# A change to a kernel

A Trainium2 kernel in raw Bass. Each change is traced through the code before it is run; then its result is given, and at the end why.

## The inputs

From the reference program:

~~~python
kernel_name = 'mk_sandwich_d1_jaxref_r8_98fb61'
~~~

The reference program's inputs, by name, type and shape:

~~~text
L0_attn_x: float32 [1, 2048, 128]
L0_attn_W_hg: float32 [256, 128]
L0_attn_W_out: float32 [128, 128]
L0_ffn_wqkv: float32 [2, 128, 1536]
L0_ffn_q_scale: float32 [2, 64]
L0_ffn_k_scale: float32 [2, 64]
L0_ffn_wo: float32 [2, 512, 128]
L0_ffn_ln_g: float32 [2, 128]
L0_ffn_ln_b: float32 [2, 128]
L0_ffn_w1: float32 [2, 128, 682]
L0_ffn_b1: float32 [2, 682]
L0_ffn_w2: float32 [2, 341, 128]
L0_ffn_b2: float32 [2, 128]
~~~

## The kernel

This version passes the check below. Parts that the changes do not touch are left out, as marked.

~~~python
from contextlib import ExitStack
import numpy as np
import concourse.bass as bass
from concourse import mybir
F32 = mybir.dt.float32
F32R = mybir.dt.float32r
BF16 = mybir.dt.bfloat16
I32 = mybir.dt.int32
ALU = mybir.AluOpType
ACT = mybir.ActivationFunctionType
AX = mybir.AxisListType
P = 128
DIM = 128
N = 2048
HEADS, DH, WINDOW = 8, 64, 64
INNER = HEADS * DH
PAIRS = HEADS // 2
HID = int(DIM * 4 * 2 / 3)
DEPTH = 2
TILES = N // P
GT = 4
GROUPS = TILES // GT
GTOK = GT * P
LAST = DEPTH * GROUPS
# ... lines 25 to 41 left out
    both = lambda a, b: np.concatenate([a, b], axis=1)
# ... lines 43 to 45 left out
def constant_block():
# ... lines 47 to 49 left out
    first = band & (c >= WINDOW)
    m = lambda ok: np.where(ok, 0.0, MASKED)
    return np.concatenate([np.eye(P), m(band), m(first)], axis=1).astype(np.float32)
def sandwich_kernel(nc, x, w_hg_t, w_out_t, wqkv, wo, ln_g, ln_b, w1, b1, w2, b2,
                    tables, head_scales, consts, out):
    ctx = ExitStack()
    with ctx:
        def sb(name, shape, dt=F32):
# ... lines 58 to 70 stand in the diff
        mask_bf = [sb(f"mask_bf{i}", [P, GT * P], BF16) for i in range(2)]
        zeros = sb("zeros", [P, P])
# ... lines 73 to 75 left out
        wqkv_raw = [sb(f"wqkv_raw{l}", [P, 3 * INNER]) for l in range(DEPTH)]
        wqkv_hi = [sb(f"wqkv_hi{l}", [P, 3 * INNER], F32R) for l in range(DEPTH)]
        w1_raw = [sb(f"w1_raw{l}", [P, 2 * HID]) for l in range(DEPTH)]
        w1_hi = [sb(f"w1_hi{l}", [P, 2 * HID], F32R) for l in range(DEPTH)]
        wqkv_lo = [sb(f"wqkv_lo{l}", [P, 3 * INNER], F32R) for l in range(DEPTH)]
        w1_lo = [sb(f"w1_lo{l}", [P, 2 * HID], F32R) for l in range(DEPTH)]
        wo_sb = [sb(f"wo_sb{l}", [P, 4, DIM]) for l in range(DEPTH)]
        w2_sb = [sb(f"w2_sb{l}", [P, 3, DIM]) for l in range(DEPTH)]
        lngb = [sb(f"lngb{l}", [P, 2]) for l in range(DEPTH)]
        b1_sb = [sb(f"b1_sb{l}", [P, 6]) for l in range(DEPTH)]
# ... lines 86 to 91 stand in the diff
        sig_gate = sb("sig_gate", [P, GTOK])
        sig_hidden = sb("sig_hidden", [P, GTOK])
# ... lines 94 to 101 stand in the diff
        ss = sb("ss", [P, 2 * HEADS])
        rn = sb("rn", [P, 2 * HEADS + GT])
        nw_x, nw_t = sb("nw_x", [P, TILES + GT]), sb("nw_t", [P, TILES + GT])
        floored = sb("floored", [P, 2 * HEADS + GT])
        minus_half = sb("minus_half", [P, 2 * HEADS])
        eps = sb("eps", [P, TILES])
        mix_floored = sb("mix_floored", [P, TILES + GT])
        dev = sb("dev", [P, TILES + GT])
# ... lines 110 to 134 left out
        shift = sb("shift", [P, TILES])
        bank = [ctx.enter_context(nc.psum_tensor(f"bank{i}", [P, 512], F32)) for i in range(4)]
        upper = ctx.enter_context(nc.psum_tensor("upper", [P, 4, 512], F32))
        bank += [upper[:, i, :] for i in range(4)]
        mix_out = upper
# ... lines 140 to 142 left out
        misc_bank = bank[7]
# ... lines 144 to 146 left out
        ht_bank, h2t_bank = bank[3], bank[4]
        y_bank = bank[3]
        init_done = sem("init_done")
        consts_in, w_mix_in, w_ffn_in = sem("consts_in"), sem("w_mix_in"), sem("w_ffn_in")
# ... lines 151 to 170 stand in the diff
        q_done, k_done, v_done = sem("q_done"), sem("k_done"), sem("v_done")
        q_rot, k_rot, squared, rn_ready = sem("q_rot"), sem("k_rot"), sem("squared"), sem("rn_ready")
# ... lines 173 to 180 left out
        wo_done, xa_ready = sem("wo_done"), sem("xa_ready")
        h2_in, carry_in, h2_ready = sem("h2_in"), sem("carry_in"), sem("h2_ready")
        h2t_done, h2t_saved, h2_split = sem("h2t_done"), sem("h2t_saved"), sem("h2_split")
# ... lines 184 to 190 stand in the diff
        block = ctx.enter_context(nc.Block())
        def need(eng, s, value):
            if isinstance(value, int) and value <= 0:
                return
            eng.wait_ge(s, value)
            if eng.engine == mybir.EngineType.SP and not isinstance(value, int):
                settle(eng)
        def settle(eng):
            eng.sem_inc(settled[eng.engine.name], 1)
# ... lines 200 to 210 left out
        def passes(eng, body, steps=None):
# ... lines 212 to 225 left out
        class Steps:
            def __init__(self, eng, s):
                self.eng, self.sem, self.base, self.n = eng, s, 0, 0
            def mark(self, ins):
                ins.then_inc(self.sem, 1)
                self.n += 1
            def catch_up(self):
                self.eng.wait_ge(self.sem, self.base + self.n)
            def link(self, ins):
                self.mark(ins)
                self.catch_up()
# ... lines 237 to 246 left out
        PIECES = 5
        @block.sync
        def _(sp):
            for g in range(GROUPS):
                sp.dma_start(x_in[:, GT * g:GT * g + GT, :], by_group(x)[g]).then_inc(x_in_done[g], 16)
# ... lines 252 to 254 left out
            for l in range(DEPTH):
                sp.dma_start(wqkv_raw[l][:, :], wqkv[l]).then_inc(w_big_in[l], 16)
                sp.dma_start(w1_raw[l][:, :], w1[l]).then_inc(w_big_in[l], 16)
            sp.dma_start(tab_raw[:, :, :], tables[0]).then_inc(tab_in, 16)
            sp.dma_start(head_scale[:, :], head_scales[0:1].broadcast_to([P, TABW])).then_inc(tab_in, 16)
            for l in range(DEPTH):
                sp.dma_start(wo_sb[l][:, :, :], wo[l].rearrange("(c p) d -> p c d", p=P)).then_inc(w_ffn_in, 16)
                sp.dma_start(w2_sb[l][:, 0:2, :], w2[l][0:256].rearrange("(c p) d -> p c d", p=P)).then_inc(w_ffn_in, 16)
                sp.dma_start(w2_sb[l][0:TAIL, 2, :], w2[l][256:HID]).then_inc(w_ffn_in, 16)
# ... lines 264 to 266 left out
                for part in range(2):
                    for c, (c0, cn) in enumerate(CHUNKS):
# ... lines 269 to 291 stand in the diff
                sp.dma_start(h2[0:1, :, 64:128], x_attn[P - 1:P, 0:GT, 64:128]).then_inc(h2_in, 16)
                sp.dma_start(h2[:, :, 0:64], x_attn[:, 1:GT + 1, 0:64]).then_inc(h2_in, 16)
                sp.dma_start(h2[1:113, :, 64:128], x_attn[0:112, 1:GT + 1, 64:128]).then_inc(h2_in, 16)
                sp.dma_start(h2[113:128, :, 64:128], x_attn[112:127, 1:GT + 1, 64:128]).then_inc(h2_in, 16)
            def load_carry(F):
                need(sp, h2_in, 64 * (F + 1))
                ends = isinstance(F, int) and F % GROUPS == GROUPS - 1
# ... lines 299 to 343 stand in the diff
                        sp.dma_start(v_mid[cur.slot][0:64, :], v_tok[(cur.slot - 1) % GT][64:128, :]).then_inc(v_mid_in[cur.slot], 16)
                        sp.dma_start(v_mid[cur.slot][64:128, :], v_tok[cur.slot][0:64, :]).then_inc(v_mid_in[cur.slot], 16)
                    if ffn:
# ... lines 347 to 361 stand in the diff
            pool.memset(k_t[:, :, 0:WINDOW], 0.0).then_inc(k_carried, 1)
            pool.memset(v_tok[GT - 1][:, :], 0.0).then_inc(init_done, 1)
# ... lines 364 to 368 left out
            pool.tensor_tensor(w_hg_lo[:, :], w_hg_raw[:, :], w_hg_hi[:, :].bitcast(F32), ALU.subtract).then_inc(w_mix_split, 1)
            def low_part(l, n, done):
# ... lines 371 to 381 stand in the diff
                pool.tensor_tensor(group_tiles(x_in, g), group_tiles(x_in, g), group_tiles(normed, g), ALU.add).then_inc(x1_ready, 1)
            def scale_table(G, j):
                pool.wait_ge(tab_in, 32 * (G + 1))
                pool.tensor_tensor(tab[:, j, :], tab_raw[:, j, :], head_scale[:, :], ALU.mult).then_inc(tab_ready, 1)
# ... lines 386 to 401 stand in the diff
                pool.tensor_scalar(floored[:, 0:2 * HEADS], ss[:, :], NORM_FLOOR, None, ALU.max).then_inc(ss_floored, 1)
                pool.wait_ge(ss_floored, t + 1)
                pool.tensor_tensor(rn[:, 0:2 * HEADS], floored[:, 0:2 * HEADS], minus_half[:, :], ALU.pow).then_inc(rn_ready, 1)
            def deviation_roots(n, variance_in, floored_in, done):
                pool.wait_ge(variance_in, n)
                pool.tensor_tensor(floored[:, 2 * HEADS:], mean_var[:, 0:GT, 1], eps[:, 0:GT], ALU.add).then_inc(floored_in, 1)
                pool.wait_ge(floored_in, n)
                pool.tensor_tensor(rn[:, 2 * HEADS:], floored[:, 2 * HEADS:], minus_half[:, 0:GT], ALU.pow).then_inc(done, 1)
            pool.wait_ge(init_done, 5)
            def body(G, layer):
                number = isinstance(G, int)
                for j in range(GT):
                    cur = At(G, j, 0, layer)
                    t = cur.t
                    if cur.valid:
# ... lines 417 to 419 left out
                        pool.tensor_tensor(rot[cur.par][:, :, 0:32], rot_cos[:, :, 0:32], rot_sin[:, :, 32:64], ALU.add).then_inc(rot_added, 1)
                        pool.tensor_tensor(rot[cur.par][:, :, 32:64], rot_cos[:, :, 32:64], rot_sin[:, :, 0:32], ALU.add).then_inc(rot_added, 1)
# ... lines 422 to 427 left out
                    if j == 3 and (G > GROUPS if number else layer == DEPTH - 1):
                        deviation_roots(G - GROUPS, y_var, y_floored, y_dev)
                    if cur.valid:
                        pool.wait_ge(rn_ready, t + 1)
                        pool.wait_ge(rot_added, 2 * (t + 1))
                        pool.tensor_tensor(rot[cur.par][:, :, :], rot[cur.par][:, :, :],
# ... lines 434 to 450 stand in the diff
                        settle(pool)
                        if cur.first:
                            pool.memset(k_t[:, :, 0:WINDOW], 0.0).then_inc(k_carried, 1)
                        else:
                            pool.tensor_copy(k_t[:, :, 0:WINDOW], k_t[:, :, GTOK:GTOK + WINDOW]).then_inc(k_carried, 1)
                    if j == 3 and (G > GROUPS if number else layer == DEPTH - 1):
                        g = G - 1 - GROUPS
                        pool.wait_ge(y_normed, g + 1)
                        pool.tensor_tensor(y_out[:, :, :], y_out[:, :, :], group_tiles(x_in, g), ALU.add).then_inc(out_ready, 1)
# ... lines 460 to 462 left out
        def _(pe):
# ... lines 464 to 474 left out
            def mixer_project(g):
# ... lines 476 to 478 left out
                for n, b in enumerate((q_bank, k_bank)):
                    cols = slice(n * P, (n + 1) * P)
# ... lines 481 to 497 left out
                mixer_out(g)
# ... lines 499 to 509 stand in the diff
                for half, (b, ready) in enumerate(((qt_bank, qt_done), (kt_bank, kt_done))):
                    for p in range(PAIRS):
                        h = half * HEADS + 2 * p
                        last = pe.transpose(b[:, p * P:(p + 1) * P], rot[a.par][:, h:h + 2, :].rearrange("p h d -> p (h d)"), ident)
# ... lines 514 to 520 left out
            def project_qkv(a):
                pe.wait_ge(ht_hi, a.group + 1)
                pe.wait_ge(ht_lo, a.group + 1)
# ... lines 524 to 565 left out
            def mix_values(a):
# ... lines 567 to 571 left out
                for h in range(HEADS):
                    head = 2 * (h % PAIRS) + h // PAIRS
                    cols = slice(head * DH, (head + 1) * DH)
# ... lines 575 to 583 left out
            def feed_forward(F, layer, t_now):
                taken = min(t_now, DEPTH * TILES) if isinstance(F, int) else t_now
                pe.wait_ge(h2t_saved, 2 * F + 1)
                for c, (c0, cn) in enumerate(CHUNKS):
# ... lines 588 to 591 left out
                    if c == 2:
                        pe.wait_ge(ot_saved, min(t_now - 3, DEPTH * TILES) if isinstance(F, int) else t_now - 3)
                        pe.wait_ge(xa_ready, min(t_now - 4, DEPTH * TILES) if isinstance(F, int) else t_now - 4)
                        pe.wait_ge(o_ready, min(t_now - 2, DEPTH * TILES) if isinstance(F, int) else t_now - 2)
# ... lines 596 to 600 left out
                for c, (c0, cn) in enumerate(CHUNKS):
                    pe.wait_ge(gated_done, 3 * F + c + 1)
                    for k in range(GT):
                        rows = cn + 1 if c == 2 else cn
                        last = pe.matmul(y_bank[:, k * P:(k + 1) * P], gated[0:rows, c, k * P:(k + 1) * P],
# ... lines 606 to 608 left out
            pe.wait_ge(init_done, 5)
# ... lines 610 to 620 stand in the diff
                    cur, prev, mid, done, after = (At(G, j, back, layer) for back in range(5))
                    ffn = j == 2 and not (number and G < 1)
                    if cur.valid:
                        project_qkv(cur)
                    if after.valid:
                        project_out(after)
                    if mid.valid:
# ... lines 628 to 634 stand in the diff
                        transpose_qk(prev)
                    if done.valid:
                        transpose_o(done)
                    if mid.valid:
                        mix_values(mid)
                    if prev.valid:
                        pe.wait_ge(q_saved, prev.t + 1)
                        pe.wait_ge(k_saved, prev.t + 1)
                    if j == 0 and not (number and not 0 <= G < LAST - 1):
# ... lines 644 to 649 stand in the diff
                        feed_forward(G - 1, (G - 1) // GROUPS if number else layer, cur.t + 1 if not number
                                     else min(cur.t + 1, DEPTH * TILES + 4))
            passes(pe, body)
        @block.scalar
        def _(act):
            act.wait_ge(w_mix_in, 32)
            act.copy(w_hg_hi[:, :], w_hg_raw[:, :]).then_inc(w_mix_high, 1)
            def high_parts(l):
                act.wait_ge(w_big_in[l], 32)
                act.copy(wqkv_hi[l][:, :], wqkv_raw[l][:, :]).then_inc(w_high, 1)
                act.copy(w1_hi[l][:, :], w1_raw[l][:, :]).then_inc(w_high, 1)
# ... lines 661 to 664 left out
            def mixer_gates(g):
                act.wait_ge(hg_done, 2 * g + 2)
                need(act, scan_done, g)
# ... lines 668 to 682 stand in the diff
                                          bias=shift[:, t:t + 1], scale=dev[:, t:t + 1])
                last.then_inc(xf_ready, 1)
            def constants():
                act.wait_ge(consts_in, 16)
                act.copy(ident_bf[:, :], ident).then_inc(const_bf, 1)
                for n, m in enumerate(mask_bf):
                    src = const[:, (n + 1) * P:(n + 2) * P]
                    act.copy(m[:, :].rearrange("p (h k) -> p h k", h=GT),
                             src.unsqueeze(1).broadcast_to([P, GT, P])).then_inc(const_bf, 1)
# ... lines 692 to 704 left out
            def save_inputs(G):
                act.wait_ge(ht_done, G + 1)
# ... lines 707 to 709 left out
            def exponentials(a, half):
# ... lines 711 to 714 left out
                for h in range(4 * half, 4 * half + 4):
                    last = act.activation(probs[:, h, :], s_bank[half][:, (h % 4) * P:(h % 4 + 1) * P], ACT.Exp,
                                          bias=neg_max[a.par][:, h:h + 1], accum_out=row_sum[a.par][:, h:h + 1])
                last.then_inc(exp_done, 1)
            def body(G, layer):
                number = isinstance(G, int)
                for j in range(GT):
                    cur, prev, mid, done = (At(G, j, back, layer) for back in range(4))
# ... lines 723 to 725 left out
                    if cur.valid:
                        act.wait_ge(v_done, cur.t + 1)
                        need(act, pv_done, cur.t - 3)
                        if not (number and cur.t < GT):
                            moved = At(G, j, 3, layer)
                            act.wait_ge(v_mid_in[moved.slot], 32 * (moved.group + 1))
                        act.copy(v_tok[cur.slot][:, :], v_bank[:, :]).then_inc(v_saved, 1)
                        need(act, ss_ready, cur.t)
                        for n, (b, read) in enumerate(((q_bank, q_rot), (k_bank, k_rot))):
                            act.wait_ge(read, 2 * (cur.t + 1))
# ... lines 736 to 743 stand in the diff
                        need(act, pv_done, mid.t)
# ... lines 745 to 748 left out
                    if prev.valid:
# ... lines 750 to 753 left out
                        if prev.slot == GT - 1:
# ... lines 755 to 760 stand in the diff
                        act.copy(o_t[:, :, :], misc_bank[:, :].rearrange("p (c t) -> p c t", c=4)).then_inc(ot_saved, 1)
                    if j == 0 and not (number and not 0 <= G < LAST - 1):
                        save_inputs(G + 1)
                    if j == 2 and not (number and G < 1):
                        F = G - 1
                        l = F // GROUPS if number else layer
                        act.wait_ge(h2t_done, F + 1)
# ... lines 768 to 770 left out
                        for c, (c0, cn) in enumerate(CHUNKS):
                            act.wait_ge(up_done, 3 * F + c + 1)
                            act.activation(gelu_g[0:cn, c, :], up_bank[c][1][0:cn, :], ACT.Gelu,
                                           bias=b1_sb[l][0:cn, 3 + c:4 + c]).then_inc(gelu_done, 1)
            passes(act, body)
        @block.vector
        def _(dve):
            steps = Steps(dve, dve_chain)
            link = steps.link
# ... lines 780 to 802 left out
            def group_stats(g, src):
                for k in range(GT):
                    last = dve.bn_stats(stats[:, GT * g + k, :], src(k))
                return last
            def inverse_deviations(g0, g1):
                cols = slice(GT * g0, GT * g1)
# ... lines 809 to 816 left out
            def group_shift(g0, g1):
                cols = slice(GT * g0, GT * g1)
                dve.scalar_tensor_tensor(shift[:, cols], mean_var[:, cols, 0], -1.0, dev[:, cols],
                                         ALU.mult, ALU.mult).then_inc(shift_ready, 1)
# ... lines 821 to 841 left out
            tile_of = lambda g: lambda k: x_in[:, GT * g + k, :]
# ... lines 843 to 859 left out
            spare = GROUPS
            def group_variances(g0, g1, done):
                for t in range(GT * g0, GT * g1):
                    last = dve.bn_aggr(mean_var[:, t, :], stats[:, t, :])
                last.then_inc(done, 1)
# ... lines 865 to 869 left out
            dve.wait_ge(mix_dev, 1)
# ... lines 871 to 874 left out
            dve.wait_ge(x1_ready, 1)
# ... lines 876 to 880 left out
            dve.wait_ge(x_dev, 1)
            for k in range(GT):
                t = GT * spare + k
                last = dve.tensor_scalar(normed[:, k, :], x_in[:, k, :], mean_var[:, t, 0:1], dev[:, t:t + 1],
                                         ALU.subtract, ALU.mult)
            last.then_inc(xf_ready, 1)
# ... lines 887 to 889 left out
            steps.mark(group_stats(2, out_of(2)))
# ... lines 891 to 896 stand in the diff
                dve.tensor_tensor(act_t_lo[:, :], ht_bank[:, :], act_t_hi[:, :].bitcast(F32), ALU.subtract).then_inc(ht_lo, 1)
            split_inputs(0)
            def rotate(a):
                dve.wait_ge(tab_ready, a.t + 1)
                need(dve, rot_added, 2 * a.t)
                for n, (b, ready, done) in enumerate(((q_bank, q_done, q_rot), (k_bank, k_done, k_rot))):
                    dve.wait_ge(ready, a.t + 1)
                    src = b[:, :].rearrange("p (h d) -> p h d", h=HEADS)
                    for m, dst in enumerate((rot_cos, rot_sin)):
                        table = tab[:, a.slot, (2 * n + m) * DH:(2 * n + m + 1) * DH]
                        dve.tensor_tensor(dst[:, n * HEADS:(n + 1) * HEADS, :], src,
                                          table.unsqueeze(1).broadcast_to([P, HEADS, DH]), ALU.mult).then_inc(done, 1)
            def sum_squares(a):
                dve.wait_ge(squared, 2 * (a.t + 1))
                need(dve, ss_floored, a.t)
                dve.tensor_reduce(ss[:, :], sq[:, :].rearrange("p (h d) -> p h d", h=2 * HEADS), AX.X, ALU.add).then_inc(ss_ready, 1)
            def variances(src, done):
# ... lines 914 to 920 left out
                last.then_inc(done, 1)
            def normalise_tiles(dst, src, ready, n):
                dve.wait_ge(ready, n)
                for k in range(GT):
                    col = 2 * HEADS + k
                    last = dve.tensor_scalar(dst[:, k, :], src[:, k, :], mean_var[:, k, 0:1], rn[:, col:col + 1],
                                             ALU.subtract, ALU.mult)
                return last
            def save_probs(a):
                dve.wait_ge(pt_done, 2 * a.t + 2)
                need(dve, pv_done, a.t)
# ... lines 932 to 943 stand in the diff
                src = s_bank[half][:, :].rearrange("p (h k) -> p h k", h=4)
                dve.tensor_reduce(neg_max[a.par][:, 4 * half:4 * half + 4], src, AX.X, ALU.max, negate=True).then_inc(max_ready, 1)
            def invert_sums(a):
                dve.wait_ge(exp_done, 2 * a.t + 2)
                steps.mark(dve.reciprocal(inv_sum[:, :], row_sum[a.par][:, :]))
            def divide_o(a):
# ... lines 950 to 954 left out
                dve.tensor_tensor(split(o_tok[:, :]), split(o_bank[:, :]), inverse, ALU.mult).then_inc(o_ready, 1)
            def split_h2(F):
                dve.wait_ge(h2t_saved, 2 * (F + 1))
                dve.tensor_tensor(h2_lo[:, :], h2_t[:, :], h2_hi[:, :].bitcast(F32), ALU.subtract).then_inc(h2_split, 1)
            def gate(F, layer, c, cn):
                dve.wait_ge(gelu_done, 3 * F + c + 1)
                dve.scalar_tensor_tensor(gated[0:cn, c, :], up_bank[c][0][0:cn, :], b1_sb[layer][0:cn, c:c + 1],
                                         gelu_g[0:cn, c, :], ALU.add, ALU.mult).then_inc(gated_done, 1)
            def place_early(G):
                if not (isinstance(G, int) and G >= LAST):
                    dve.wait_ge(xa_ready, GT * G + 2)
# ... lines 966 to 973 stand in the diff
                dve.wait_ge(carry_in, 16 * (F + 1))
                place_early(F + 1)
                if layer == 0:
                    dve.nop().then_inc(y_ready, 1)
            def body(G, layer):
                number = isinstance(G, int)
                for j in range(GT):
                    cur, prev, mid, done, after = (At(G, j, back, layer) for back in range(5))
# ... lines 982 to 987 left out
                    if done.valid and j != 3:
                        divide_o(done)
                    if mid.valid and j != 3:
                        row_max(mid, 1)
                    if cur.valid:
                        rotate(cur)
# ... lines 994 to 1007 stand in the diff
                    if ffn:
# ... lines 1009 to 1020 stand in the diff
                    if ffn:
                        split_h2(G - 1)
                    if j == 2:
                        if mid.valid:
                            invert_sums(mid)
                            divide_o(mid)
                        for half in range(2):
# ... lines 1028 to 1038 stand in the diff
                            gate(G - 1, l, c, cn)
                        finish_group(G - 1, l)
                    elif j == 2 and number and G == 0:
# ... lines 1042 to 1066 left out
~~~

## The check

Each version is built for the chip and then run in the instruction-level simulator with its race detector on. The run must end, and the outputs must be finite and agree with the reference within bounds. A version can fail by a data race, a semaphore race, a deadlock, NaN or inf, wrong values, a read of memory that it has not written, or a refusal by the build. The simulator fills memory that was never written with NaN and refuses most reads of bytes that still belong to an earlier tile.

## Change 1, to the kernel above

~~~diff
--- before.py
+++ after.py
@@ -58,13 +58,13 @@
             return ctx.enter_context(nc.sbuf_tensor(name, shape, dt))
         def sem(name):
             return ctx.enter_context(nc.semaphore(name))
-        group_in = nc.dram_tensor("group_in", (LAST, 1 + GTOK, DIM), F32, kind="Internal").ap()
-        def tiles_of(ap):
-            return ap.rearrange("(k p) d -> p k d", p=P)
         def group_tiles(ap, g):
             return ap[:, GT * g:GT * g + GT, :] if isinstance(g, int) else ap[:, bass.ds(GT * g, GT), :]
         def by_group(ap):
             return ap.rearrange("(g k p) d -> g p k d", k=GT, p=P)
+        def stream_tile(t, layer):
+            n = t - TILES * layer
+            return stream[:, n, :] if isinstance(n, int) else stream[:, bass.ds(n, 1), :].rearrange("p k d -> p (k d)")
         const = sb("const", [P, 3 * P])
         ident = const[:, 0:P]
         ident_bf = sb("ident_bf", [P, P], BF16)
@@ -86,6 +86,7 @@
         head_scale = sb("head_scale", [P, TABW])
         x_in = sb("x_in", [P, TILES, DIM])
         normed = sb("normed", [P, TILES, DIM])
+        stream = normed
         act_t_hi = sb("act_t_hi", [P, GTOK], F32R)
         act_t_lo = sb("act_t_lo", [P, GTOK], F32R)
         coef_a = sb("coef_a", [P, GTOK])
@@ -94,8 +95,7 @@
         value_b = sb("value_b", [P, GTOK])
         scan_h = sb("scan_h", [P, GTOK])
         scan_carry = sb("scan_carry", [P, 1])
-        h_tok = sb("h_tok", [P, GT, DIM])
-        x_res = sb("x_res", [P, GT, DIM])
+        h_tok = sb("h_tok", [P, GT + 1, DIM])
         tab_raw = sb("tab_raw", [P, GT, TABW])
         tab = sb("tab", [P, GT, TABW])
         sq = sb("sq", [P, 2 * INNER])
@@ -151,20 +151,18 @@
         x_in_done = [sem(f"x_in_done{g}") for g in range(GROUPS)]
         hidden_read, x1_ready = sem("hidden_read"), sem("x1_ready")
         w_big_in = [sem(f"w_big_in{l}") for l in range(DEPTH)]
-        low_split = sem("low_split")
+        low_split, mix_used = sem("low_split"), sem("mix_used")
         mix_var, mix_dev, x_var, x_dev, mix_floor = sem("mix_var"), sem("mix_dev"), sem("x_var"), sem("x_dev"), sem("mix_floor")
         const_bf, w_mix_split, w_split = sem("const_bf"), sem("w_mix_split"), sem("w_split")
-        zero_row, zeros_ready = sem("zero_row"), sem("zeros_ready")
+        zeros_ready = sem("zeros_ready")
         w_mix_high, w_high = sem("w_mix_high"), sem("w_high")
         xn_ready, xnt_done, xnt_hi, xnt_lo = sem("xn_ready"), sem("xnt_done"), sem("xnt_hi"), sem("xnt_lo")
         hg_done, sig_done, scan_done = sem("hg_done"), sem("sig_done"), sem("scan_done")
         mixed, k_carried = sem("mixed"), sem("k_carried")
         mix_act, shift_ready = sem("mix_act"), sem("shift_ready")
         early_moved = sem("early_moved")
-        xf_ready, xf_stored = sem("xf_ready"), sem("xf_stored")
+        xf_ready = sem("xf_ready")
         h_in, tab_in = sem("h_in"), sem("tab_in")
-        h_first_in, x_res_first = sem("h_first_in"), sem("x_res_first")
-        res_in = [sem(f"res_in{i}") for i in range(GT)]
         v_mid_in = [sem(f"v_mid_in{i}") for i in range(GT)]
         tab_ready = sem("tab_ready")
         ht_done, ht_hi, ht_lo = sem("ht_done"), sem("ht_hi"), sem("ht_lo")
@@ -184,7 +182,7 @@
         up_done, gelu_done, gated_done = sem("up_done"), sem("gelu_done"), sem("gated_done")
         down_done, y_read, y_ready = sem("down_done"), sem("y_read"), sem("y_ready")
         out_ready, stored = sem("out_ready"), sem("stored")
-        FIRST_LAYER = 32 * GROUPS
+        OUT_BASE = 16
         y_normed = sem("y_normed")
         dve_chain = sem("dve_chain")
         settled = {e.name: sem(f"settled_{e.name}") for e in (mybir.EngineType.SP, mybir.EngineType.DVE, mybir.EngineType.Pool, mybir.EngineType.PE)}
@@ -269,23 +267,27 @@
                         src = b1[l][part * HID + c0:part * HID + c0 + cn].rearrange("(p a) -> p a", a=1)
                         sp.dma_start(b1_sb[l][0:cn, 3 * part + c:3 * part + c + 1], src).then_inc(w_ffn_in, 16)
             sp.wait_ge(zeros_ready, 1)
-            sp.dma_start(group_in[0, 0:1, :], zeros[0:1, :]).then_inc(zero_row, 16)
-            sp.dma_start(group_in[GROUPS, 0:1, :], zeros[0:1, :]).then_inc(stored, 16)
-            sp.dma_start(h_tok[0:1, 0, 64:128], zeros[0:1, 64:128]).then_inc(h_first_in, 16)
-            sp.wait_ge(zero_row, 16)
-            sp.wait_ge(stored, 16)
-            def load_group(G):
+            sp.sem_inc(stored, OUT_BASE)
+            def load_group(G, layer):
+                if isinstance(G, int):
+                    layer = G // GROUPS
+                if layer == 0:
+                    sp.wait_ge(xf_ready, G + 1 if isinstance(G, int) else GROUPS)
+                else:
+                    sp.wait_ge(y_ready, G + 1 - GROUPS if isinstance(G, int) else GROUPS)
                 need(sp, ht_done, G)
-                sp.dma_start(h_tok[:, :, 0:64], tiles_of(group_in[G, 1:1 + GTOK, 0:64])).then_inc(h_in, 16)
-                sp.dma_start(h_tok[:, :, 64:128], tiles_of(group_in[G, 0:GTOK, 64:128])).then_inc(h_in, 16)
+                n, first = GT * (G - GROUPS * layer), isinstance(G, int) and G % GROUPS == 0
+                if first:
+                    sp.dma_start(h_tok[:, 1:, :], stream[:, n:n + GT, :]).then_inc(h_in, 16)
+                elif isinstance(G, int):
+                    sp.dma_start(h_tok[:, :, :], stream[:, n - 1:n + GT, :]).then_inc(h_in, 16)
+                else:
+                    sp.dma_start(h_tok[:, :, :], stream[:, bass.ds(n - 1, GT + 1), :]).then_inc(h_in, 16)
             def load_tables(G):
                 need(sp, tab_ready, GT * G)
                 sp.dma_start(tab_raw[:, :, :], tables[G]).then_inc(tab_in, 16)
                 sp.dma_start(head_scale[:, :], head_scales[G:G + 1].broadcast_to([P, TABW]) if isinstance(G, int)
                              else head_scales[bass.ds(G, 1), :].broadcast_to([P, TABW])).then_inc(tab_in, 16)
-            def load_residual(G, j):
-                need(sp, xa_ready, GT * (G - 1) + j + 1)
-                sp.dma_start(x_res[:, j, :], group_in[G, 1 + j * P:1 + (j + 1) * P, :]).then_inc(res_in[j], 16)
             def load_h2(F):
                 need(sp, xa_ready, GT * F + GT)
                 need(sp, early_moved, F + 1)
@@ -299,45 +301,20 @@
                 last = zeros[P - 1:P, 64:128] if ends else x_attn[P - 1:P, GT, 64:128]
                 sp.dma_start(x_attn[P - 1:P, 0, 64:128], last).then_inc(carry_in, 16)
             def store(F, layer):
-                if layer == 0:
-                    need(sp, y_ready, F + 1)
-                    sp.dma_start(tiles_of(group_in[F + GROUPS, 1:1 + GTOK, :]), y[:, :, :]).then_inc(stored, 16)
-                    if not (isinstance(F, int) and F == GROUPS - 1):
-                        sp.dma_start(group_in[F + GROUPS + 1, 0:1, :], y[P - 1:P, GT - 1, :]).then_inc(stored, 16)
-                else:
+                if layer == DEPTH - 1:
                     need(sp, out_ready, F - GROUPS + 1)
                     sp.dma_start(by_group(out)[F - GROUPS], y_out[:, :, :]).then_inc(stored, 16)
                 need(sp, carry_in, 16 * (F + 1))
-            def store_mixed(g):
-                sp.dma_start(tiles_of(group_in[g, 1:1 + GTOK, :]), group_tiles(normed, g)).then_inc(xf_stored, 16)
-                if not (isinstance(g, int) and g == GROUPS - 1):
-                    src = normed[P - 1:P, GT * g + GT - 1, :]
-                    sp.dma_start(group_in[g + 1, 0:1, :], src).then_inc(xf_stored, 16)
-            sp.wait_ge(xf_ready, 1)
-            sp.dma_start(h_tok[1:113, :, 64:128], normed[0:112, 0:GT, 64:128]).then_inc(h_first_in, 16)
-            sp.dma_start(h_tok[113:128, :, 64:128], normed[112:127, 0:GT, 64:128]).then_inc(h_first_in, 16)
-            sp.dma_start(h_tok[0:1, 1:GT, 64:128], normed[P - 1:P, 0:GT - 1, 64:128]).then_inc(h_first_in, 16)
-            sp.dma_start(h_tok[:, :, 0:64], normed[:, 0:GT, 0:64]).then_inc(h_first_in, 16)
-            store_mixed(0)
-            sp.dma_start(x_res[:, :, :], normed[:, 0:GT, :]).then_inc(x_res_first, 16)
             def body(G, layer):
                 number = isinstance(G, int)
                 for j in range(GT):
                     cur = At(G, j, 0, layer)
                     if j == 0 and not (number and not 0 <= G < LAST - 1):
                         load_tables(G + 1)
-                        if layer == 0 or (number and G <= GROUPS):
-                            need(sp, stored, 16 + 32 * (G - 1))
-                        else:
-                            sp.wait_ge(stored, FIRST_LAYER)
-                        if number and G == 0:
-                            sp.wait_ge(xf_stored, 16 * 4)
-                        load_group(G + 1)
+                        load_group(G + 1, layer)
                     ffn = j == 0 and not (number and G < 1)
                     if ffn:
                         load_h2(G - 1)
-                    if cur.valid and not (number and cur.t < GT):
-                        load_residual(cur.group, cur.slot)
                     if cur.valid:
                         need(sp, pv_done, cur.t - 3)
                         need(sp, v_saved, cur.t + 1)
@@ -347,15 +324,10 @@
                         load_carry(G - 1)
                         if number and G == LAST:
                             store(LAST - 2, DEPTH - 1)
-                    if number and G <= 0 and cur.t in (2, 3, 4):
-                        sp.wait_ge(xf_ready, cur.t)
-                        store_mixed(cur.t - 1)
-                if number and G == 0:
-                    sp.wait_ge(xf_stored, 16 * (2 * GROUPS - 1))
                 if not (number and (G < 1 or G == LAST - 1)):
                     store(G - 1, (G - 1) // GROUPS if number else layer)
             passes(sp, body)
-            sp.wait_ge(stored, FIRST_LAYER + 16 * GROUPS)
+            sp.wait_ge(stored, OUT_BASE + 16 * GROUPS)
         @block.gpsimd
         def _(pool):
             pool.memset(zeros[:, :], 0.0).then_inc(zeros_ready, 1)
@@ -371,11 +343,16 @@
                 pool.wait_ge(w_high, 2 * l + (1 if n < 3 else 2))
                 lo, raw, hi, cols = low_pieces(l)[n]
                 pool.tensor_tensor(lo[:, cols], raw[:, cols], hi[:, cols].bitcast(F32), ALU.subtract).then_inc(done, 1)
-            def mixer_roots(cols, variance_in, n, done):
+            def low_half(G):
+                pool.wait_ge(w_high, 4)
+                for lo, raw, hi, n in ((wqkv_lo[1], wqkv_raw[1], wqkv_hi[1], 3 * INNER // 2), (w1_lo[1], w1_raw[1], w1_hi[1], HID)):
+                    cols = bass.ds(G * n - n, n)
+                    pool.tensor_tensor(lo[:, cols], raw[:, cols], hi[:, cols].bitcast(F32), ALU.subtract).then_inc(w_split, 1)
+            def mixer_roots(cols, variance_in, n, done, floors):
                 count = cols.stop - cols.start
                 pool.wait_ge(variance_in, n)
                 pool.tensor_tensor(mix_floored[:, cols], mean_var[:, cols, 1], eps[:, 0:count], ALU.add).then_inc(mix_floor, 1)
-                pool.wait_ge(mix_floor, 2 * n - (1 if variance_in is mix_var else 0))
+                pool.wait_ge(mix_floor, floors)
                 pool.tensor_tensor(dev[:, cols], mix_floored[:, cols], minus_half[:, 0:count], ALU.pow).then_inc(done, 1)
             def add_mixed(g):
                 pool.wait_ge(mix_act, g + 1)
@@ -386,16 +363,19 @@
             first, spare, later = slice(0, GT), slice(TILES, TILES + GT), slice(GT, TILES)
             pool.wait_ge(scan_done, 1)
             low_part(0, 0, low_split)
-            mixer_roots(first, mix_var, 1, mix_dev)
+            mixer_roots(first, mix_var, 1, mix_dev, 1)
             add_mixed(0)
-            mixer_roots(spare, x_var, 1, x_dev)
+            scale_table(0, 0)
+            scale_table(0, 1)
+            mixer_roots(spare, x_var, 1, x_dev, 2)
             pool.wait_ge(scan_done, GROUPS)
-            scale_table(0, 0)
             low_part(0, 1, low_split)
             low_part(0, 2, low_split)
-            mixer_roots(later, mix_var, 2, mix_dev)
-            for j in range(1, GT):
-                scale_table(0, j)
+            mixer_roots(later, mix_var, 2, mix_dev, 3)
+            scale_table(0, 2)
+            scale_table(0, 3)
+            low_part(0, 3, low_split)
+            low_part(0, 4, low_split)
             def norm_roots(t):
                 pool.wait_ge(ss_ready, t + 1)
                 settle(pool)
@@ -434,17 +414,11 @@
                                            rn[:, 0:2 * HEADS].unsqueeze(2).broadcast_to([P, 2 * HEADS, DH]),
                                            ALU.mult).then_inc(rot_scaled, 1)
                     if number and G == -1 and cur.t == 0:
-                        for g in range(1, GROUPS):
-                            add_mixed(g)
-                    if number and G == -1 and cur.t == 1:
-                        mixer_roots(later, x_var, 2, x_dev)
+                        mixer_roots(slice(GT, 2 * GT), x_var, 2, x_dev, 4)
                     if number and G == -1 and cur.t == 2:
-                        low_part(0, 3, low_split)
-                        low_part(0, 4, low_split)
-                    if number and G == 0:
-                        low_part(1, j, w_split)
-                        if j == GT - 1:
-                            low_part(1, GT, w_split)
+                        mixer_roots(slice(2 * GT, TILES), x_var, 3, x_dev, 5)
+                    if not number and layer == 0 and j == 2:
+                        low_half(G)
                     if cur.valid and cur.slot == 0 and not (number and G < 0):
                         pool.wait_ge(k_saved, t)
                         pool.wait_ge(s_done, 2 * (t - GT + 1))
@@ -499,11 +473,19 @@
             mixer_out(GROUPS - 1)
             def transpose_inputs(G):
                 if isinstance(G, int) and G == 0:
-                    pe.wait_ge(h_first_in, 16 * 5)
+                    pe.wait_ge(xf_ready, 1)
+                    tiles = [stream[:, k, :] for k in range(GT)]
                 else:
-                    pe.wait_ge(h_in, 32 * G)
-                for k in range(GT):
-                    last = pe.transpose(ht_bank[:, k * P:(k + 1) * P], h_tok[:, k, :], ident)
+                    pe.wait_ge(h_in, 16 * G)
+                    settle(pe)
+                    tiles = [h_tok[:, k + 1, :] for k in range(GT)]
+                before = zeros if isinstance(G, int) and G % GROUPS == 0 else h_tok[:, 0, :]
+                pe.matmul(ht_bank[64:128, 0:1], before[:, 64:128], ident[:, P - 1:P], start=True, stop=True)
+                for k, tile in enumerate(tiles):
+                    n = P if k < GT - 1 else P - 1
+                    pe.matmul(ht_bank[64:128, k * P + 1:k * P + 1 + n], tile[:, 64:128], ident[:, 0:n],
+                              start=True, stop=True)
+                    last = pe.transpose(ht_bank[0:64, k * P:(k + 1) * P], tile[:, 0:64], ident)
                 last.then_inc(ht_done, 1)
             def transpose_qk(a):
                 pe.wait_ge(rot_scaled, a.t + 1)
@@ -610,11 +592,12 @@
             pe.wait_ge(const_bf, 3)
             pe.wait_ge(w_ffn_in, W_IN)
             pe.wait_ge(low_split, 3)
+            pe.wait_ge(zeros_ready, 1)
             transpose_inputs(0)
             def body(G, layer):
                 number = isinstance(G, int)
                 if number and G == GROUPS - 1:
-                    pe.wait_ge(w_split, PIECES)
+                    pe.wait_ge(w_split, 4)
                 if number and G == 0:
                     pe.wait_ge(low_split, PIECES)
                 for j in range(GT):
@@ -628,7 +611,7 @@
                         transpose_probs(mid, 0)
                         transpose_probs(mid, 1)
                     if number and G == -1 and j == 2:
-                        pe.wait_ge(mix_act, GROUPS)
+                        pe.wait_ge(mix_act, 1)
                     if prev.valid:
                         if j == 3:
                             pe.wait_ge(y_read, G + 1)
@@ -644,6 +627,8 @@
                         transpose_inputs(G + 1)
                     if ffn:
                         transpose_h2(G - 1)
+                    if number and G == -1 and j == 2:
+                        pe.wait_ge(mix_used, GROUPS - 1)
                     if prev.valid:
                         scores(prev)
                     if ffn:
@@ -668,15 +653,21 @@
                 act.activation(sig_hidden[:, :], q_bank[:, :], ACT.Sigmoid).then_inc(sig_done, 1)
                 act.activation(sig_gate[:, :], k_bank[:, :], ACT.Sigmoid).then_inc(sig_done, 1)
                 act.activation(coef_a[:, :], k_bank[:, :], ACT.Sigmoid, scale=-1.0).then_inc(sig_done, 1)
+            def shift_inputs(g):
+                act.wait_ge(shift_ready, 2)
+                for k in range(GT):
+                    t = GT * g + k
+                    last = act.activation(x_in[:, t, :], x_in[:, t, :], ACT.Identity, bias=shift[:, t:t + 1])
+                last.then_inc(mix_act, 1)
             def mixer_normalise(g):
-                act.wait_ge(shift_ready, 1 if g == 0 else 2)
+                act.wait_ge(shift_ready, 1)
                 for k in range(GT):
                     t = GT * g + k
                     last = act.activation(normed[:, t, :], mix_out[:, g, k * P:(k + 1) * P], ACT.Identity,
                                           bias=shift[:, t:t + 1], scale=dev[:, t:t + 1])
                 last.then_inc(mix_act, 1)
             def input_normalise(g):
-                act.wait_ge(shift_ready, 3)
+                act.wait_ge(shift_ready, 3 if g == 1 else 4)
                 for k in range(GT):
                     t = GT * g + k
                     last = act.activation(normed[:, t, :], x_in[:, t, :], ACT.Identity,
@@ -736,8 +727,8 @@
                             act.activation(sq[:, n * INNER:(n + 1) * INNER], b[:, :], ACT.Square).then_inc(squared, 1)
                     if number and G == -1 and cur.t == 0:
                         for g in range(1, GROUPS):
-                            mixer_normalise(g)
-                    if number and G <= 0 and cur.t in (2, 3, 4):
+                            shift_inputs(g)
+                    if number and G == 0 and cur.t in (3, 4):
                         input_normalise(cur.t - 1)
                     if mid.valid:
                         act.wait_ge(pt_done, 2 * mid.t + 1)
@@ -755,6 +746,8 @@
                             act.wait_ge(k_carried, prev.group + 1)
                         act.copy(k_t[:, :, WINDOW + prev.slot * P:WINDOW + (prev.slot + 1) * P],
                                  kt_bank[:, :].rearrange("p (c t) -> p c t", c=PAIRS)).then_inc(k_saved, 1)
+                    if number and G == -1 and cur.t == 1:
+                        input_normalise(1)
                     if done.valid:
                         act.wait_ge(ot_done, done.t + 1)
                         need(act, wo_done, done.t)
@@ -891,6 +884,13 @@
             dve.wait_ge(mixed, GROUPS)
             link(group_stats(3, out_of(3)))
             group_variances(1, GROUPS, mix_var)
+            def add_mixed(g):
+                dve.wait_ge(mix_act, g + 1)
+                for k in range(GT):
+                    t = GT * g + k
+                    last = dve.scalar_tensor_tensor(x_in[:, t, :], mix_out[:, g, k * P:(k + 1) * P], dev[:, t:t + 1], x_in[:, t, :],
+                                                    ALU.mult, ALU.add)
+                last.then_inc(mix_used, 1)
             def split_inputs(G):
                 dve.wait_ge(ht_hi, G + 1)
                 need(dve, v_done, GT * G)
@@ -932,12 +932,10 @@
                 dve.tensor_copy(probs_t[:, 4:8, :], pt_bank[1][:, :].rearrange("p (h t) -> p h t", h=4)).then_inc(pt_saved1, 1)
             def add_residual(a):
                 dve.wait_ge(wo_done, a.t + 1)
-                if isinstance(a.t, int) and a.t < GT:
-                    dve.wait_ge(x_res_first, 16)
-                else:
-                    dve.wait_ge(res_in[a.slot], 16 * a.group)
+                if a.layer == 0:
+                    dve.wait_ge(xf_ready, a.group + 1 if isinstance(a.t, int) else GROUPS)
                 dst = x_early[:, a.slot, :] if a.slot < 2 else x_attn[:, a.slot + 1, :]
-                dve.tensor_tensor(dst, misc_bank[:, 0:DIM], x_res[:, a.slot, :], ALU.add).then_inc(xa_ready, 1)
+                dve.tensor_tensor(dst, misc_bank[:, 0:DIM], stream_tile(a.t, a.layer), ALU.add).then_inc(xa_ready, 1)
             def row_max(a, half):
                 dve.wait_ge(s_done, 2 * a.t + 1 + half)
                 need(dve, exp_done, 2 * (a.t - 1))
@@ -966,8 +964,10 @@
                     dve.tensor_copy(x_attn[:, 1:3, :], x_early[:, :, :]).then_inc(early_moved, 1)
             def finish_group(F, layer):
                 dve.wait_ge(down_done, F + 1)
-                dve.wait_ge(stored, 16 + 32 * F if layer == 0 else FIRST_LAYER)
-                add = dve.tensor_tensor(y[:, :, :], y_bank[:, :].rearrange("p (k d) -> p k d", k=GT),
+                if layer == 0:
+                    dve.wait_ge(ht_done, F + 2)
+                    settle(dve)
+                add = dve.tensor_tensor(group_tiles(stream, F) if layer == 0 else y[:, :, :], y_bank[:, :].rearrange("p (k d) -> p k d", k=GT),
                                         x_attn[:, 1:GT + 1, :], ALU.add)
                 add.then_inc(y_read, 1)
                 dve.wait_ge(y_read, F + 2)
@@ -994,14 +994,19 @@
                     if number and G == -1 and cur.t == 0:
                         dve.wait_ge(mix_dev, 2)
                         group_shift(1, GROUPS)
-                    if number and G == -1 and cur.t == 2:
-                        dve.wait_ge(x_dev, 2)
-                        group_shift(1, GROUPS)
+                    if number and G == -1 and cur.t == 1:
+                        add_mixed(1)
+                        dve.wait_ge(mix_used, 1)
+                        link(group_stats(1, tile_of(1)))
+                        group_variances(1, 2, x_var)
+                    if number and G == 0 and cur.t == 3:
+                        dve.wait_ge(x_dev, 3)
+                        group_shift(2, GROUPS)
                     if after.valid:
                         add_residual(after)
                     if j == 0 and number and G == LAST:
                         variances(y, y_var)
-                        dve.wait_ge(stored, FIRST_LAYER + 16 * (LAST - 2 - GROUPS))
+                        dve.wait_ge(stored, OUT_BASE + 16 * (LAST - 2 - GROUPS))
                         normalise_tiles(y_out, y, y_dev, LAST - 1 - GROUPS).then_inc(y_normed, 1)
                     if mid.valid and j != 1:
                         save_probs(mid)
@@ -1009,12 +1014,20 @@
                         normalise_tiles(h2, h2, h2_dev, G).then_inc(h2_ready, 1)
                     if cur.valid:
                         sum_squares(cur)
+                    if number and G == -1 and cur.t == 1:
+                        add_mixed(2)
+                        add_mixed(3)
+                    if number and G == -1 and cur.t == 2:
+                        dve.wait_ge(mix_used, 3)
+                        group_stats(2, tile_of(2))
+                        link(group_stats(3, tile_of(3)))
+                        group_variances(2, GROUPS, x_var)
                     if norm:
                         dve.wait_ge(h2_in, 64 * G)
                         variances(h2, h2_var)
                     if final:
                         variances(y, y_var)
-                        need(dve, stored, FIRST_LAYER + 16 * (G - 1 - GROUPS))
+                        need(dve, stored, OUT_BASE + 16 * (G - 1 - GROUPS))
                         normalise_tiles(y_out, y, y_dev, G - GROUPS).then_inc(y_normed, 1)
                     if j == 0 and not (number and not 0 <= G < LAST - 1):
                         split_inputs(G + 1)
@@ -1028,11 +1041,8 @@
                             if prev.valid:
                                 row_max(prev, half)
                         if number and G == -1:
-                            for g in range(1, GROUPS):
-                                dve.wait_ge(x1_ready, g + 1)
-                                last = group_stats(g, tile_of(g))
-                            link(last)
-                            group_variances(1, GROUPS, x_var)
+                            dve.wait_ge(x_dev, 2)
+                            group_shift(1, 2)
                     if ffn:
                         l = (G - 1) // GROUPS if number else layer
                         for c, (c0, cn) in enumerate(CHUNKS):
~~~

### Trace

1. The hunks, in order.
 - DRAM `group_in` goes; `stream_tile` is added and `stream = normed` aliases the [P, 16, 128] buffer.
 - `h_tok` grows to GT+1 tiles; `x_res` goes.
 - Semaphores: `mix_used` is new; `zero_row`, `xf_stored`, `h_first_in`, `x_res_first`, `res_in` go; `OUT_BASE = 16` replaces `FIRST_LAYER`.
 - SP: `load_group` copies SBUF to SBUF from `stream`; layer 0 is no longer stored; `sp.sem_inc(stored, OUT_BASE)` stands in for a DMA.
 - Pool: `low_half(G)`, `mixer_roots` with an explicit floor count, reordered pieces.
 - PE: `transpose_inputs` shifts the upper 64 channels by matmuls into `ht_bank[64:128]`.
 - ACT: `shift_inputs` replaces `mixer_normalise` for groups 1 to 3; `input_normalise` moves.
 - DVE: `add_mixed`, `add_residual` from `stream`, `finish_group` into `stream`, statistics in two parts.

2. `mix_floor` counts. Pool calls run first (1), spare (2), later (3), then slice(4,8) (4) and slice(8,16) (5). The waits are 1, 2, 3, 4, 5. `mix_var` reaches 1 and 2; `x_var` reaches 1 in the prologue, then 2 and 3 through `group_variances(1, 2)` and `(2, GROUPS)`. Every count agrees.

3. `shift_ready` counts. The prologue gives 1, DVE at cur.t 0 gives 2, `group_shift(1, 2)` at cur.t 2 gives 3, `group_shift(2, GROUPS)` at cur.t 3 gives 4. `shift_inputs` waits 2, `input_normalise(1)` 3, the others 4. With G = -1 the trips have cur.t as negative unless At offsets it; the printed pairs `G == -1 and cur.t == 0` and `G == 0 and cur.t in (3, 4)` show that t is offset: at G = -1, j = 1, 2, 3 give t = 0, 1, 2, and G = 0 begins at t = 3. Thus `G == -1 and j == 2` is t = 1.

4. `group_shift(1, 2)` sits in DVE's `if j == 2:` branch, on the `G == -1` trip, so at t = 1. `x_var` 2 is issued in the same trip, earlier (t = 1, after `after.valid`). Pool serves it with `mixer_roots(slice(GT, 2 * GT), x_var, 2, ...)` at t = 0, after `rot_scaled` for tile 0. Could Pool block there while DVE needs Pool? DVE at t = 1 runs `rotate(cur)` first, which waits `tab_ready` 2 and `rot_added` 2; both are issued by Pool before that wait. Then `add_mixed(1)` waits `mix_act` 2 from ACT. ACT runs `shift_inputs` at t = 0 behind `shift_ready` 2, which DVE gives at t = 0. No cycle.

5. Next, ACT's `input_normalise(1)` at t = 1 waits `shift_ready` 3. It stands before `done.valid` and after the prev block (tile 0). DVE reaches `group_shift(1, 2)` after `sum_squares(1)`, which needs `squared` 4; ACT emits that earlier in its trip. It also passes `add_mixed(2)`, `add_mixed(3)`, `row_max(prev, half)` for tile 0, hence `scores(0)` on PE. PE before scores waits `mix_used` 3, which DVE emits before row_max. Scores need `q_saved` and `k_saved` 1, which ACT issues before `input_normalise(1)`. The order holds. Pool's second `mixer_roots` at t = 2 waits `x_var` 3, given by DVE at t = 2 after `sum_squares(2)`; that one needs `ss_floored` 2, from Pool's t = 1 work. Closed.

6. PSUM `mix_out = upper` is banks 4 to 7. DVE now reads banks 5, 6, 7 as late as t = 1. PE's wait moves to `mix_act` 1 at the prev point and `mix_used` 3 before scores. Between them `transpose_qk(prev)` writes `qt_bank` and `kt_bank`, whose numbers are left out. Bank 4 holds group 0, read by ACT before `mix_act` 1, and PE also writes q, k, v banks at t = 0 and 1. If qt or kt lay in banks 5 to 7, `add_mixed` would race. The split wait suggests that this trip touches only bank 4 and low banks before scores; `misc_bank = bank[7]` is used by done tiles, absent at t = 1. The definitions are not shown, so no fault follows.

7. `xf_ready` counts: DVE's spare normalise gives 1; `input_normalise(1)`, (2), (3) give 2, 3, 4. `load_group(G+1)` for layer 0 waits G + 2 under its parameter: 2 for group 1. Which layer goes to group 4? `layer = G // GROUPS` gives 1, and `y_ready` must reach 1. At dynamic G the layer argument belongs to body's G, and waits use `GROUPS` as a constant: `xf_ready` 4 or `y_ready` 4. Dynamic layer 1 trips load groups after 4, and `y_ready` 4 demands all layer-0 groups to be finished.

8. Does that deadlock? Group 3 of layer 0 is finished with F = 3 in trip G = 4, at j = 2. A dynamic layer 1 load occurs at j = 0 of its trip. Peeled trips around G = 3 and 4 are numbers: PE tests `number and G == GROUPS - 1`, and `store` runs F = G - 1 for `layer`. If trip 4 is a number, `load_group(5)` waits `y_ready` 2, fine. For the loop over G = 5, 6 `y_ready` is already 4. The old code had `number and G <= GROUPS`, so trip 4 was expected to be a number. Consistent.

9. `finish_group` for layer 0 writes `stream` tiles of F over the old input. Readers include `load_group(F + 1)`, which reads tile 4F+3, closed by `ht_done` F + 2 (transposed only after `h_in`), and `add_residual` of group F on the same DVE, complete since `load_h2(F)` waits `xa_ready` 4F + 4 and DVE waits `h2_in`. For F = 3, `ht_done` 5 means `transpose_inputs(4)`. That waits `h_in` 64, and `load_group(4)` waits `y_ready` 1 and `ht_done` 4. Issued at trip 3, so before trip 4's finish. But layer 1 group 4 reads tiles 0 to 3 after F = 0 is written. Closed.

10. `h_in` now rises 16 per group: group 1 waits 16, group 4 waits 64. One DMA each, with `need(sp, ht_done, G)` before the next, so no mixed increments. For the first group of layer 1 `h_tok[:, 0, :]` is not loaded and `before` is `zeros`. Good.

11. The shift: the output at column 0 is `before` row P-1, through `ident[:, P - 1:P]` as rhs with lhsT `before[:, 64:128]`; out[c, 0] = before[127, c]. Tile columns go to k·128+1 on, with 127 columns for the last. Output partitions 64:128 with M = 64. `start=True` on every piece clears bits only, and nothing accumulates. A plain fp32 matmul by an identity is close to exact. `transpose` into [0:64] uses other quadrants. The four-pass fp32 behaviour is not described, but the values agree.

12. `low_half(G)` runs in dynamic trips of layer 0 at j = 2. `cols = bass.ds(G * n - n, n)`: G = 1 gives 0, G = 2 gives n. Two trips, two increments each: 4, matching `pe.wait_ge(w_split, 4)` at G = 3. Widths 768 and HID = 341 cover 1536 and 682. The loop's G range of 1 and 2 agrees with numeric G = 0 and G = 3.

13. `stored`: SP's `sem_inc` of 16 then DMA increments of 16; final wait 16 + 64. DVE waits OUT_BASE + 16·k for k stores. The sequencer increment is ordered before SP's own DMAs, and at most one output store is outstanding, since `y_normed` waits on the previous one. `y_ready` for layer 0 comes from a `dve.nop()` after `carry_in` and `place_early`; `finish_group` waits `y_read` F + 2 on the add, so the write has landed.

14. Layer 0 `add_residual` in a dynamic trip waits `xf_ready` 4; ACT gives it at t = 4, in trip G = 0, before. In layer 1 the same DVE wrote stream and waited on `y_read`. `a.layer` for tiles crossing layers depends on `At`, left out; its `layer` is used by `stream_tile` in the same manner. SP's `x_in` reads are not affected; the final Pool sum `y_out + group_tiles(x_in, g)` needs the complete x1, and `shift_inputs` plus `add_mixed` build x_in + shift + dev·mix, equal to the old result.

15. No fault is established. The riskiest access is the layer-0 overwrite of `stream`, closed by `dve.wait_ge(ht_done, F + 2)`; the unseen bank map at step 6 leaves some risk. The forecast is a pass.

Verdict before the run: it passes the check (chance of passing: 71 in 100).

### Result

The version passed the check. It also gave the right result on a Trainium2 chip.

## Why change 1 passed

A near version failed with a data race:

~~~text
PsumBankConflict: PSUM bank conflict (core 0): PE WRITE(upper) and the earlier DVE READ(upper) both use PSUM bank 6, partitions 0-31, and nothing orders them: the earlier instruction is DVE instruction #163 and engine PE is only synchronized with DVE instructions through #154.
[cut]
~~~

From that version to this one:

~~~diff
--- before.py
+++ after.py
@@ -891,8 +891,5 @@
                     last = dve.scalar_tensor_tensor(x_in[:, t, :], mix_out[:, g, k * P:(k + 1) * P], dev[:, t:t + 1], x_in[:, t, :],
                                                     ALU.mult, ALU.add)
-                    if k < GT - 1:
-                        steps.mark(last)
-                dve.sem_inc(mix_used, 1)
-                return last
+                last.then_inc(mix_used, 1)
             def split_inputs(G):
                 dve.wait_ge(ht_hi, G + 1)
@@ -999,5 +996,6 @@
                         group_shift(1, GROUPS)
                     if number and G == -1 and cur.t == 1:
-                        link(add_mixed(1))
+                        add_mixed(1)
+                        dve.wait_ge(mix_used, 1)
                         link(group_stats(1, tile_of(1)))
                         group_variances(1, 2, x_var)
@@ -1019,6 +1017,7 @@
                     if number and G == -1 and cur.t == 1:
                         add_mixed(2)
-                        link(add_mixed(3))
+                        add_mixed(3)
                     if number and G == -1 and cur.t == 2:
+                        dve.wait_ge(mix_used, 3)
                         group_stats(2, tile_of(2))
                         link(group_stats(3, tile_of(3)))
~~~

The easiest break is the handover of `upper`. Change 1 makes DVE read group g straight from `mix_out[:, g, ...]`, so group 2 sits in bank 6, and lets PE proceed towards `scores` after `pe.wait_ge(mix_used, GROUPS - 1)`, a wait for 3. The line that keeps it right is `last.then_inc(mix_used, 1)`: the increment hangs on the last read of each group, so 3 means those reads have finished.

The near version put the count in a separate `dve.sem_inc(mix_used, 1)` after the reads. For group 2 its returned `last` was discarded, and `link(add_mixed(3))` caught up only after the third increment. Its run names a PE write and DVE read #163 in bank 6, with PE ordered only through #154. The message gives no source line; the read is likely in `add_mixed(2)`.

The rule comes from the Trainium skill's PSUM page: an update attached to an engine instruction fires on its completion, while an increment carried by a sequencer instruction can fire with the engine still working, and VectorE's queue is strict FIFO.

The same increment serves `dve.wait_ge(mix_used, 3)` ahead of the statistics that read `x_in`.

The trace in hindsight. The forecast was right. Step 6 looked at the right banks, but its doubt was over PE writes before the `mix_used` wait, left on unseen bank definitions and a guess ("The split wait suggests"); it never quoted `last.then_inc(mix_used, 1)`. Step 15 then named the `stream` overwrite as riskiest.

False in step 3: "`group_shift(1, 2)` at cur.t 2"; the call sits in DVE's `if j == 2:` branch at G = -1, which is t = 1, as step 4 says. False in step 4: "after `after.valid`"; the block that issues `x_var` 2 stands before `if after.valid:`. False in step 14: "SP's `x_in` reads"; the printed SP line writes `x_in`.

Steps 5, 8, 12 and 14 lean partly on left-out lines (`q_saved`, `passes`, `At`). The pass settles in the simulator, and on the chip for the run made, the doubts over bank order and the peeled trips.

To carry over. When a change hands PSUM banks from VectorE reads to TensorE writes through a semaphore, check that the increment is attached to the last reading instruction itself or to a later engine instruction of VectorE, and not to a separate sequencer increment after it with no wait on that read and no explicit drain between.
